# A change to a kernel

A Trainium2 kernel in raw Bass. Each change is traced through the code before it is run; then its result is given, and at the end why.

## The inputs

From the reference program:

~~~python
kernel_name = 'mk_perceiver_d4_seqx_r2_40ef1f'
~~~

The reference program's inputs, by name, type and shape:

~~~text
x: float32 [8, 64, 512]
ctx_1024: float32 [8, 512, 512]
mask_BxSxS2_ff0: float32 [8, 64, 512]
L0_xattn_Wq: float32 [512, 512]
L0_xattn_bq: float32 [512]
L0_xattn_Wk: float32 [512, 512]
L0_xattn_bk: float32 [512]
L0_xattn_Wv: float32 [512, 512]
L0_xattn_bv: float32 [512]
L0_xattn_Wo: float32 [512, 512]
L0_xattn_bo: float32 [512]
L0_attn_w_qkv: float32 [1536, 512]
L0_attn_w_proj: float32 [512, 512]
L0_ffn_ln_scale: float32 [512]
L0_ffn_ln_bias: float32 [512]
L0_ffn_gate_w: float32 [8, 512]
L0_ffn_Wg: float32 [8, 512, 1024]
L0_ffn_Wu: float32 [8, 512, 1024]
L0_ffn_Wd: float32 [8, 1024, 512]
L0_ffn_sWg: float32 [512, 1024]
L0_ffn_sWu: float32 [512, 1024]
L0_ffn_sWd: float32 [1024, 512]
L1_xattn_Wq: float32 [512, 512]
L1_xattn_Wk: float32 [512, 512]
L1_xattn_Wv: float32 [512, 512]
L1_xattn_Wo: float32 [512, 512]
L1_xattn_pre_g: float32 [512]
L1_xattn_pre_b: float32 [512]
L1_xattn_ln_g: float32 [512]
L1_xattn_ln_b: float32 [512]
L1_attn_in_proj_W: float32 [4096, 512]
L1_attn_in_proj_b: float32 [4096]
L1_attn_conv_w: float32 [1024, 4]
L1_attn_conv_b: float32 [1024]
L1_attn_dyn_W: float32 [96, 1024]
L1_attn_dyn_b: float32 [96]
L1_attn_dt_c: float32 [32]
L1_attn_selB_W: float32 [64, 1024]
L1_attn_selC_W: float32 [64, 1024]
L1_attn_seldt_W: float32 [32, 1024]
L1_attn_beta_W: float32 [32, 1024]
L1_attn_beta_b: float32 [32]
L1_attn_rg_W: float32 [32, 1024]
L1_attn_rg_b: float32 [32]
L1_attn_ug_W: float32 [32, 1024]
L1_attn_ug_b: float32 [32]
L1_attn_Q_W: float32 [2048, 1024]
L1_attn_out_W: float32 [512, 1024]
L1_attn_D: float32 [1024]
L1_attn_rms_w: float32 [512]
L1_attn_gn_w: float32 [1024]
L1_attn_gn_b: float32 [1024]
L1_ffn_gate_W: float32 [512, 4]
L1_ffn_gate_b: float32 [4]
L1_ffn_W1: float32 [4, 512, 512]
L1_ffn_b1: float32 [4, 512]
L1_ffn_g1: float32 [4, 512]
L1_ffn_be1: float32 [4, 512]
L1_ffn_W2: float32 [4, 512, 512]
L1_ffn_b2: float32 [4, 512]
L1_ffn_g2: float32 [4, 512]
L1_ffn_be2: float32 [4, 512]
L2_xattn_Wq: float32 [512, 512]
L2_xattn_bq: float32 [512]
L2_xattn_Wk: float32 [512, 512]
L2_xattn_bk: float32 [512]
L2_xattn_Wv: float32 [512, 512]
L2_xattn_bv: float32 [512]
L2_attn_ln1_g: float32 [2, 512]
L2_attn_ln1_b: float32 [2, 512]
L2_attn_wq: float32 [2, 512, 512]
L2_attn_bq: float32 [2, 512]
L2_attn_wk: float32 [2, 512, 512]
L2_attn_bk: float32 [2, 512]
L2_attn_wv: float32 [2, 512, 512]
L2_attn_bv: float32 [2, 512]
L2_attn_wo: float32 [2, 512, 512]
L2_attn_bo: float32 [2, 512]
L2_attn_ln2_g: float32 [2, 512]
L2_attn_ln2_b: float32 [2, 512]
L2_attn_w1: float32 [2, 512, 2048]
L2_attn_b1: float32 [2, 2048]
L2_attn_w2: float32 [2, 2048, 512]
L2_attn_b2: float32 [2, 512]
L2_attn_lnf_g: float32 [512]
L2_attn_lnf_b: float32 [512]
L2_ffn_Wg: float32 [512, 8]
L2_ffn_W1: float32 [8, 512, 2048]
L2_ffn_W2: float32 [8, 2048, 512]
L3_xattn_Wq: float32 [512, 512]
L3_xattn_bq: float32 [512]
L3_xattn_Wk: float32 [512, 512]
L3_xattn_bk: float32 [512]
L3_xattn_Wv: float32 [512, 512]
L3_xattn_bv: float32 [512]
L3_xattn_Wo: float32 [512, 512]
L3_xattn_bo: float32 [512]
L3_attn_Wq: float32 [512, 512]
L3_attn_bq: float32 [512]
L3_attn_Wk: float32 [512, 512]
L3_attn_bk: float32 [512]
L3_attn_Wv: float32 [512, 512]
L3_attn_bv: float32 [512]
L3_attn_Wo: float32 [512, 512]
L3_attn_bo: float32 [512]
L3_attn_W1: float32 [512, 2048]
L3_attn_b1: float32 [2048]
L3_attn_W2: float32 [2048, 512]
L3_attn_b2: float32 [512]
L3_attn_g1: float32 [512]
L3_attn_beta1: float32 [512]
L3_attn_g2: float32 [512]
L3_attn_beta2: float32 [512]
L3_ffn_gate_w: float32 [32, 512]
L3_ffn_gate_b: float32 [32]
L3_ffn_w1: float32 [32, 513, 2048]
L3_ffn_w2: float32 [32, 2049, 512]
~~~

## The kernel

This version passes the check below. Parts that the changes do not touch are left out, as marked.

~~~python
from contextlib import ExitStack, contextmanager
import numpy as np
import concourse.bass as bass
from concourse import mybir
F32 = mybir.dt.float32
ACT = mybir.ActivationFunctionType
ALU = mybir.AluOpType
X = mybir.AxisListType.X
P = 128
B, S, D = 8, 64, 512
N = B * S
T = N // P
C = D // P
SK = 512
KC = SK // P
# ... lines 16 to 24 left out
    def at(self, n):
        return self.sem, self.base + n
# ... lines 27 to 32 left out
class Chain:
# ... lines 34 to 41 left out
    def end(self):
        assert not self.per or self.n == self.per, (self.n, self.per)
class Machine:
# ... lines 45 to 51 left out
        self.ident = self.sb("identity", [P, P])
# ... lines 53 to 65 left out
        self.ps = ctx.enter_context(nc.psum_tensor("banks", [P, 8, 512], F32))
# ... lines 67 to 100 left out
    def block(self, *credits):
        for s in self.marks.values():
            s.base = s.made
        if credits:
            with self.nc.Block() as b:
                @b.gpsimd
                def _(pool):
                    for signal, n in credits:
# ... lines 109 to 114 stand in the diff
        @block.gpsimd
        def _(pool):
            step = Chain(pool, made)
            step(pool.memset(m.ident[:], 0.0))
            step(pool.affine_select(out=m.ident[:], in_=m.ident[:], compare_op=ALU.not_equal, fill=1.0,
# ... lines 120 to 127 left out
def start_loads(sp, ahead):
    for signal, *pairs in (ahead if isinstance(ahead, list) else [ahead] if ahead else []):
        for dst, src in pairs:
            sp.dma_start(dst, src).then_inc(*signal.up(16))
def send(block, ahead):
    if ahead:
        @block.sync
        def _(sp):
            start_loads(sp, ahead)
def normalise(m, dst, src, eps, dstT=None, scale=None, bias=None, ahead=None, vectors=None, again=None, once=None,
              by_step=False):
    summed, ready, rooted = m.sig("moments_step"), m.sig("variance_ready"), m.sig("rstd_ready")
    normed, turned = m.sig("tile_normed"), m.sig("turned")
    with m.block() as block:
        send(block, ahead)
        landed = (vectors.sem, vectors.made) if vectors else None
        def take(eng, c):
            out, bank = dstT[:, c, :], m.ps[:, c, :]
            if by_step:
                out, bank = out.rearrange("p (s b) -> p b s", b=B), bank.rearrange("p (b s) -> p b s", b=B)
            eng.wait_ge(*turned.at(c + 1))
            if eng is m.nc.scalar:
                m.nc.scalar.activation(out, bank, ACT.Identity, bias=0.0 if bias is None else bias[:, c:c + 1],
# ... lines 151 to 158 left out
        def _(dve):
# ... lines 160 to 173 left out
            for t in range(T):
                ins = dve.tensor_scalar(dst[:, t, :], src[:, t, :], m.mv[:, t, 0:1], m.rstd[:, t:t + 1],
                                        ALU.subtract, ALU.mult)
                if dstT is not None:
                    ins.then_inc(*normed.up())
# ... lines 179 to 193 left out
                pool.wait_ge(*ready.at(2))
                pool.wait_ge(*rooted.at(1))
                pool.tensor_tensor(m.rstd_once[:], m.den_once[:], m.minus_half[:], ALU.pow).then_inc(*rooted.up())
# ... lines 197 to 202 stand in the diff
                            pe.wait_ge(*normed.at(t + 1))
                        ins = pe.transpose(m.ps[:, c, t * P:(t + 1) * P], dst[:, t, c * P:(c + 1) * P], m.ident[:])
                    ins.then_inc(*turned.up())
# ... lines 206 to 211 left out
def linear_features(m, outs, kchunks=C, sent=None, ahead=None, beside=None, on_pool=None):
# ... lines 213 to 216 left out
    with m.block() as block:
        first = (sent.sem, sent.made) if sent else landed[0].at(16)
        @block.sync
        def _(sp):
# ... lines 221 to 223 left out
            start_loads(sp, ahead)
# ... lines 225 to 303 left out
class HalfNorm:
# ... lines 305 to 310 left out
        self.ready, self.rooted, self.normed = m.sig("half_var_ready"), m.sig("half_rstd_ready"), m.sig("half_normed")
        self.turned, self.taken = m.sig("half_turned"), m.sig("half_turned_taken")
# ... lines 313 to 338 left out
    def scaled(self, dve, half):
        m = self.m
        dve.wait_ge(*self.rooted.at(half + 1))
        for t in (2 * half, 2 * half + 1):
            dve.tensor_scalar(self.n[:, t, :], self.src[:, t, :], m.mv[:, t, 0:1], m.rstd2[:, t, 0:1],
                              ALU.subtract, ALU.mult).then_inc(*self.normed.up())
# ... lines 345 to 350 left out
    def turn(self, pe, half):
        m = self.m
        for c in range(C):
            for i in range(2):
                t = 2 * half + i
                if c == 0:
                    pe.wait_ge(*self.normed.at(t + 1))
# ... lines 358 to 361 left out
    def take(self, act, half):
# ... lines 363 to 365 left out
        for c in range(C):
# ... lines 367 to 369 left out
            bank = m.ps[:, self.banks[(2 * half + c // 2) % len(self.banks)], (c % 2) * 256:(c % 2) * 256 + 256]
            if self.by_step:
                out = m.yT[:, c, :].rearrange("p (s b) -> p b s", b=B)[:, 4 * half:4 * half + 4, :]
                bank = bank.rearrange("p (b s) -> p b s", b=4)
            act.activation(out, bank, ACT.Identity,
                           bias=0.0 if self.bias is None else self.bias[:, c:c + 1],
                           scale=1.0 if self.scale is None else self.scale[:, c:c + 1]).then_inc(*self.taken.up())
class HalfFeatures:
# ... lines 378 to 385 left out
    def product_of(self, pe, q):
# ... lines 387 to 389 left out
        _, w, _, _, landed = self.outs[o]
# ... lines 391 to 395 left out
        for k in range(C):
            if n == 0:
                pe.wait_ge(*self.norm.taken.at(C * half + k + 1))
# ... lines 399 to 401 left out
    def take(self, eng, q):
# ... lines 403 to 408 left out
        dst, _, bias, f, _ = self.outs[o]
        if not mine and self.norm.vectors:
            eng.wait_ge(self.norm.vectors.sem, self.norm.vectors.made)
        out, bank = dst[:, mm, 256 * half:256 * half + 256], m.ps[:, self.banks[q % len(self.banks)], 0:256]
        eng.wait_ge(*self.product.at(q + 1))
        if mine:
            eng.activation(out, bank, f, bias=0.0 if bias is None else bias[:, mm:mm + 1]).then_inc(*self.taken_a.up())
        elif bias is None:
            eng.tensor_copy(out, bank).then_inc(*self.taken_v.up())
        else:
            eng.tensor_scalar(out, bank, bias[:, mm:mm + 1], None, ALU.add).then_inc(*self.taken_v.up())
def tokens_then_features(m, dst, srcT, w, kchunks, brow, add, there, norm, outs=None, also=None, ahead=None,
# ... lines 421 to 425 left out
    with m.block() as block:
        @block.sync
        def _(sp):
            start_loads(sp, ahead)
# ... lines 430 to 434 left out
        def _(pe):
# ... lines 436 to 462 left out
                norm.turn(pe, 0)
            if feats:
# ... lines 465 to 470 stand in the diff
                for q in range(EARLY, 2 * feats.G):
                    feats.product_of(pe, q)
# ... lines 473 to 510 left out
def norm_then_features(m, norm, outs, ahead=None, on_pool=None):
    step_s = m.sig("norm_step")
    feats = HalfFeatures(m, outs, norm, (6, 7, 0, 1), share=True)
    with m.block() as block:
# ... lines 515 to 520 stand in the diff
                feats.product_of(pe, q)
        @block.scalar
        def _(act):
# ... lines 524 to 562 left out
def cross_attention(m, oT, qT, hd, scale, wkb, wvb, ctxT, kbias=None, vcol=None, mask=None, clip=None, knorm=None,
                    ahead=None, inside=None, head=None):
    J = D // hd // 2
# ... lines 566 to 574 left out
    projected, k_taken, v_taken, q_spread = s("kv_projected"), s("k_taken"), s("v_taken"), s("q_spread")
# ... lines 576 to 582 left out
    split = not knorm
    PROD = 14
    wmixed, mixed, multiplied, copied = s("weights_mixed"), s("ctx_mixed"), s("quarters_product"), s("quarters_copied")
    offset, joined, pstep = s("quarters_offset"), s("quarters_joined"), s("mix_step")
# ... lines 587 to 590 left out
    with m.local(inside=inside, kT=[P, 2, C, SK], v=[P, 2, KC, D], qs=[P, 2, C, S],
                 pr=[P, R, SK], prT=[P, RP, KC, P], sc=[P, 2, SK if pre else 1], col=[P, 2, J, 4],
                 extra=[P, max(few, 1), SK if few else 1], extraT=[P, C if knorm else 1, SK if knorm else 1],
                 wsum=[P, 2, 5, 2, MIX if split else 1], csum=[P, 2, 3, 2, MIX if split else 1],
                 part=[P, 3, 2, MIX if split else 1], bsum=[P, 2]) as \
            (kT, v, qs, pr, prT, sc, col, extra, extraT, wsum, csum, part, bsum), \
            m.block((o_taken, 1), (turned_taken, TBN), *([(multiplied, 1), (joined, 4)] if split else [])) as block:
        ps = m.ps
# ... lines 599 to 605 left out
        def halves(bank):
            return ps[:, bank, :].rearrange("p (r n) -> p r n", r=2)
        def run(eng, body, per=0, steps=vstep):
            with repeat(eng, B // 2 - 1) as i:
# ... lines 610 to 612 left out
                if per:
                    step.end()
# ... lines 615 to 618 left out
        def _(sp):
            if head:
                start_loads(sp, head_loads[:2])
            if knorm:
                sp.dma_start(extra[:], m.d["ctx"][0]).then_inc(*tok_landed.up(16))
            if head:
                start_loads(sp, head_loads[2:])
# ... lines 626 to 635 stand in the diff
            if mask is not None:
                load_mask(0, 0)
            def body(b, par, last, _):
                if mask is not None and not (last and par == 1):
                    sp.wait_ge(*max_ready.at(J * b + 1))
                    load_mask(b + 1, 1 - par)
                if not last:
                    sp.wait_ge(*(multiplied.at(PROD * b + 1) if split else projected.at(UN * b + UN)))
                    sp.dma_start(ctxT[:, par], m.d["ctxT"][b + 2]).then_inc(*ctx_landed[par].up(16))
                    if knorm:
                        sp.wait_ge(*k_turned.at(C * b + 2 * C))
                        sp.dma_start(extra[:], m.d["ctx"][b + 2]).then_inc(*tok_landed.up(16))
            if split:
# ... lines 649 to 651 left out
        def _(pool):
# ... lines 653 to 662 left out
            def offsets(b, par, kind, step):
# ... lines 664 to 668 left out
                for i in range(2):
                    pool.wait_ge(*joined.at(done + i + 1))
# ... lines 671 to 693 left out
        def _(pe):
            def unit(b, par, u, first=False):
# ... lines 696 to 699 left out
                if u < 2:
                    if not first:
                        pe.wait_ge(*v_taken.at(KC * b + u - 1))
                elif u < C + 2:
                    pe.wait_ge(*k_taken.at(C * b + u - 1))
                else:
                    pe.wait_ge(*v_taken.at(KC * b + u - C - 1))
# ... lines 707 to 715 left out
            def quarter_product(b, par, n):
# ... lines 717 to 731 left out
                else:
                    pe.wait_ge(*joined.at(8 * b + 4 * kind + (i + 3 if i < 2 else i)))
# ... lines 734 to 739 left out
            def turn_context(b, c, first=False):
                if c == 0:
                    pe.wait_ge(*kn_ready.at(b + 1))
                if not (first and c == 0):
                    pe.wait_ge(*kn_taken.at(C * b + c))
                for k in range(KC):
                    ins = pe.transpose(ps[:, 7, k * P:(k + 1) * P], extra[:, k, c * P:(c + 1) * P], m.ident[:])
                ins.then_inc(*k_turned.up())
            def await_scores(b, g, first=False):
                if not first:
                    pe.wait_ge(*exp_done.at(J * b + G * g))
                if g == 0:
                    pe.wait_ge(*q_spread.at(b + 1))
                    if split and not first:
                        pe.wait_ge(*joined.at(8 * b))
                    else:
                        pe.wait_ge(*k_taken.at(C * b + C))
            def scores(par, g):
                for r in range(G):
                    rows = slice(hd * r, hd * r + hd)
                    for half in range(2):
                        c = 2 * g + half
                        ins = pe.matmul(ps[S * half:S * half + S, 2 + r, :], qs[rows, par, c, :], kT[rows, par, c, :],
# ... lines 763 to 768 stand in the diff
                    feats.product_of(pe, q)
                    if q >= feats.G:
                        turn_context(0, q - feats.G, True)
                pe.wait_ge(*feats.taken_a.at(feats.G))
                pe.wait_ge(*feats.taken_v.at(feats.G))
            elif knorm:
                for c in range(C):
                    turn_context(0, c, True)
            pe.wait_ge(*w_landed.at(2 * here))
            for u in range(UN):
                unit(0, 0, u, True)
# ... lines 780 to 788 stand in the diff
                pe.wait_ge(*turned_taken.at(TBN + J * b + G * g + G))
                if g == 0:
                    pe.wait_ge(*(joined.at(8 * b + 4) if split else v_taken.at(KC * b + KC)))
                    pe.wait_ge(*o_taken.at(b + 1))
                for half in range(2):
                    c = 2 * g + half
                    for k in range(KC):
                        for r in range(G):
                            rows = slice(hd * r, hd * r + hd)
                            ins = pe.matmul(ps[rows, 6, c * S:(c + 1) * S], v[:, par, k, c * P + hd * r:c * P + hd * r + hd],
                                            prT[:, G * g + r, k, S * half:S * half + S],
                                            start=(k == 0), stop=(k == KC - 1))
                ins.then_inc(*attended.up())
            def body(b, par, last, _):
                end = last and par == 1
                for j in range(J):
                    n = J * b + j
                    if j + 2 == G:
                        await_scores(b, 1)
                    elif j + 2 == J and not end:
# ... lines 809 to 811 left out
                    for k in range(KC):
                        ins = pe.transpose(ps[:, TB[j % 2], k * P:(k + 1) * P], pr[:, j % R, k * P:(k + 1) * P],
                                           m.ident[:])
# ... lines 815 to 817 left out
                    elif j + 2 == J and not end:
                        scores(1 - par, 0)
                    if not end and split:
                        for n in quarters_of(j):
                            quarter_product(b, par, n)
                    elif not end:
                        for u in range(U * j, U * j + U):
                            unit(b + 1, 1 - par, u)
                            if knorm and not last and u >= C:
# ... lines 827 to 832 stand in the diff
            def spread(b, par, first=False):
                if not first:
                    act.wait_ge(*scored.at(2 * b - 1))
# ... lines 836 to 841 left out
            def copy_quarters(b, par, n):
# ... lines 843 to 846 left out
                if i == 0:
                    act.wait_ge(*joined.at(8 * b + 4 * kind + 4))
# ... lines 849 to 856 left out
            def take_context(b, c, first=False):
                act.wait_ge(*k_turned.at(C * b + c + 1))
                if c == 0 and not first:
                    act.wait_ge(*projected.at(UN * b - UN + C))
                act.activation(extraT[:, c, :], ps[:, 7, :], ACT.Identity, bias=knorm[1][:, c:c + 1],
                               scale=knorm[0][:, c:c + 1]).then_inc(*kn_taken.up())
            def power(b, par, j):
                act.wait_ge(*max_ready.at(J * b + j + 1))
# ... lines 865 to 868 left out
            def divide(b, par, j):
                act.wait_ge(*inverted.at(J * b + j + 1))
                act.activation(pr[:, j % R, :], pr[:, j % R, :], ACT.Copy, scale=col[:, par, j, 3:4])\
                   .then_inc(*scaled.up())
            if head:
                norm.take(act, 0)
                norm.take(act, 1)
                for q in range(2 * feats.G):
                    feats.take(act, q)
                    if q >= feats.G:
                        take_context(0, q - feats.G, True)
                act.wait_ge(*feats.taken_v.at(feats.G))
            elif knorm:
                for c in range(C):
                    take_context(0, c, True)
# ... lines 884 to 895 stand in the diff
                    if j == 0 and not end:
                        spread(b + 1, 1 - par)
                    if j + 2 < J:
                        power(b, par, j + 2)
                    elif not end:
                        power(b + 1, 1 - par, j + 2 - J)
                    if not end and split:
                        for n in quarters_of(j):
                            copy_quarters(b, par, n)
                    elif not end:
                        for u in range(U * j, U * j + U):
                            if u < C:
                                take_k(b + 1, 1 - par, u)
                            elif knorm and not last:
                                take_context(b + 2, u - C)
                    if j + 2 < J:
                        divide(b, par, j + 2)
                    elif not end:
                        divide(b + 1, 1 - par, j + 2 - J)
            run(act, body)
        @block.vector
        def _(dve):
            def norm_context(b, step):
                dve.wait_ge(*tok_landed.at(16 * b + 16))
                for k in range(KC):
                    ins = dve.bn_stats(m.stats[:, k, :], extra[:, k, :])
                step(ins)
                dve.memset(m.den[:], 0.0)
                for k in range(KC):
                    ins = dve.bn_aggr(m.mv[:, k, :], m.stats[:, k, :])
                step(ins)
                dve.tensor_scalar(m.den[:], m.mv[:, :, 1], 1e-5, None, ALU.add).then_inc(*var_ready.up())
                dve.wait_ge(*rooted.at(b + 1))
                for k in range(KC):
                    ins = dve.tensor_scalar(extra[:, k, :], extra[:, k, :], m.mv[:, k, 0:1], m.rstd[:, k:k + 1],
                                            ALU.subtract, ALU.mult)
                ins.then_inc(*kn_ready.up())
            def row_max(b, par, j, step, first=False):
                dve.wait_ge(*scored.at(2 * b + j // G + 1))
                src = ps[:, 2 + j % G, :]
                if pre and not first:
                    dve.wait_ge(*exp_done.at(J * b + j - 1))
# ... lines 938 to 947 left out
            def invert(b, par, j):
                dve.wait_ge(*exp_done.at(J * b + j + 1))
                dve.reciprocal(col[:, par, j, 3:4], col[:, par, j, 2:3]).then_inc(*inverted.up())
            def take_v(b, par, r):
                dve.wait_ge(*projected.at(UN * b + C + r + 1))
                dve.tensor_copy(v[:, par, r, :], ps[:, r % 2, :]).then_inc(*v_taken.up())
            def join_quarters(b, par, n):
# ... lines 955 to 964 left out
                dve.tensor_tensor(target(kind, 1 - par, keys, cols), halves(n % 2), part[:, which], ALU.add)\
                   .then_inc(*joined.up())
# ... lines 967 to 977 left out
            if knorm:
                norm_context(0, step)
# ... lines 980 to 985 stand in the diff
                row_max(0, 0, j, step, True)
# ... lines 987 to 994 stand in the diff
                    dve.wait_ge(*turned.at(J * b + j + 1))
                    dve.tensor_copy(prT[:, j % RP, :, :], ps[:, TB[j % 2], :].rearrange("p (k n) -> p k n", k=KC))\
                       .then_inc(*turned_taken.up())
                    if j + 2 < J:
                        row_max(b, par, j + 2, step)
                    elif not end:
                        row_max(b + 1, 1 - par, j + 2 - J, step)
                    if j == 0 and knorm and not last:
                        norm_context(b + 2, step)
                    if not end and split:
                        for n in quarters_of(j):
                            join_quarters(b, par, n)
                    elif not end:
# ... lines 1008 to 1010 left out
                    if j + 2 < J:
                        invert(b, par, j + 2)
                    elif not end:
                        invert(b + 1, 1 - par, j + 2 - J)
# ... lines 1015 to 1022 left out
            run(dve, body, 2 * ((2 if pre else 1) * J + (2 if knorm else 0)))
def attention(m, z, qT, kT, wv, wo, v_sent, out_sent, scale, vrow=None, orow=None, clip=None, bound=None, custom=False,
              ahead=None, inside=None, norm=None, feats=None, rope=None):
    H, hd, R, H2 = 16, 32, 4, 8
    W = hd if custom else hd + 1
    s = m.sig
    scored, scores_taken, centred, powered = s("self_scored"), s("self_scores_taken"), s("self_centred"), s("self_exp")
    v_done, v_taken, v_ready = s("self_values"), s("self_values_taken"), s("self_value_extras")
    turned, turned_taken, attended, normed = s("self_turned"), s("self_turned_taken"), s("self_attended"), s("self_normed")
    o_turned, o_taken, product, added, step_s = s("self_o_turned"), s("self_o_taken"), s("self_product"), s("self_added"), s("self_step")
    with m.local(inside=inside, sc=[P, 2, H, S], prT=[P, 2, H2, P], v=[P, B, H2, W], o=[P, 2, D], oT=[P, 2, C, P], col=[P, T, 4, H],
                 vbias=[P, H2, hd], edge=[P, S], mix=[P, D]) as (sc, prT, v, o, oT, col, vbias, edge, mix), \
            m.block() as block:
        ps = m.ps
# ... lines 1037 to 1045 left out
        def _(pool):
# ... lines 1047 to 1053 left out
            if vrow is not None:
                pool.wait_ge(v_sent.sem, v_sent.made)
                for q in range(2):
                    rows = slice(64 * q, 64 * q + 64)
                    if q or not custom:
                        pool.wait_ge(*v_ready.at(q + (0 if custom else 1)))
# ... lines 1060 to 1063 left out
        def _(pe):
# ... lines 1065 to 1083 left out
            def turn_probs(t, g):
                if g == 0:
                    pe.wait_ge(*powered.at(t + 1))
                if t == 0 and g == 0:
                    pe.wait_ge(*v_taken.at(1))
                else:
                    pe.wait_ge(*turned_taken.at(2 * t + g))
                for i in range(R):
                    pair = sc[:, t % 2, 8 * g + 2 * i:8 * g + 2 * i + 2, :].rearrange("p h n -> p (h n)")
                    ins = pe.transpose(ps[:, 4, i * P:(i + 1) * P], pair, m.ident[:])
                ins.then_inc(*turned.up())
            def attend(t):
                pe.wait_ge(*turned_taken.at(2 * t + 2))
                if t:
                    pe.wait_ge(*normed.at(t))
                else:
                    pe.wait_ge(*v_taken.at(T))
                    if not custom:
# ... lines 1102 to 1109 left out
                if custom:
                    for side in range(2):
                        for q in range(2):
                            keys = slice(64 * q, 64 * q + 64)
                            ins = pe.matmul(ps[S * side:S * side + S, 5 + q, 256:512], m.ones[keys, 0:S],
# ... lines 1115 to 1123 stand in the diff
            def project(t):
                pe.wait_ge(*o_taken.at(t + 1))
                if t == 0:
# ... lines 1127 to 1214 left out
        def _(dve):
# ... lines 1216 to 1243 left out
            def take_values(t):
# ... lines 1245 to 1247 left out
                if vrow is None:
                    dve.tensor_copy(dst, src).then_inc(*v_taken.up())
                else:
                    if t == 0:
                        dve.wait_ge(*v_ready.at(2 if custom else 3))
                    dve.tensor_tensor(dst, src, vbias[:].unsqueeze(1).to_broadcast([P, 2, H2, hd]), ALU.add)\
                       .then_inc(*v_taken.up())
# ... lines 1255 to 1264 left out
            def normalise_output(t):
# ... lines 1266 to 1269 left out
                if custom:
# ... lines 1271 to 1278 left out
                    dve.tensor_tensor(dst, part, spread(inverse), ALU.mult).then_inc(*normed.up())
# ... lines 1280 to 1284 left out
                dve.tensor_tensor(dst, raw[:, :, :, 0:hd], spread(inverse), ALU.mult).then_inc(*normed.up())
# ... lines 1286 to 1337 left out
def L0_xattn_and_attn(m):
# ... lines 1339 to 1342 left out
    with m.local(qT=[P, C, N], oT=[P, C, N], w=[P, C, D], bo=[P, D], b=[P, 3, C],
# ... lines 1344 to 1360 left out
        tokens_then_features(m, m.x, oT, w, C, bo[:], m.x, out_sent, HalfNorm(m, m.x, m.y, 1e-5),
                             [(qT, wkb, None, ACT.Identity, qk_sent), (kT, wvb, None, ACT.Identity, qk_sent)],
                             ahead=[(qk_sent, (wkb[:], d["L0_attn_w_q"]), (wvb[:], d["L0_attn_w_k"]), (bound[:], d["causal"])),
                                    (v_sent, (wv, d["L0_attn_w_v"]))], on_pool=slots_cleared)
        attention(m, m.x, qT, kT, wv, w, v_sent, out_sent, 32 ** -0.5, clip=100.0, bound=bound[:], custom=True,
                  ahead=(out_sent, (w[:], d["L0_attn_w_proj"])))
def L3_xattn(m, chunks, bo):
# ... lines 1368 to 1372 left out
    with m.local(b=[P, 3, C]) as (b,):
# ... lines 1374 to 1377 left out
        cross_attention(m, oT, qT, 32, 32 ** -0.5, wkb, wvb, ctxT, b[:, 1, :], b[:, 2, :],
                        ahead=(out_sent, (w, d["L3_xattn_Wo"])), inside=slots(7, 13))
    return oT, w, out_sent
def L0_ffn(m):
# ... lines 1382 to 1425 left out
    with m.local(ring=[P, R, C * F], gw=[P, C, E], gws=[P, 2, C, E], ln=[P, 2, C], before=[P, E, E], place=[P, E]) as \
# ... lines 1427 to 1446 left out
        with m.local(hs=[P, FC, N], xt=[P, 2, D], xT=[P, 2, C, P], sg=[P, 2, HALF], h=[P, F], hT=[P, FC, P], o=[P, 2, D],
# ... lines 1448 to 1512 left out
            def _(pe):
# ... lines 1514 to 1548 left out
                def turn_x(p):
                    pe.wait_ge(*x_landed[p % 2].at(16 * (p // 2 + 1)))
                    if p:
                        pe.wait_ge(*x_taken.at(p))
# ... lines 1553 to 1564 stand in the diff
                    pe.wait_ge(*x_taken.at(p + 1))
                    for kind, (name, signal) in enumerate((("Wg", gate_done), ("Wu", lift_done))):
                        for slot in group:
# ... lines 1568 to 1584 left out
                    for half in range(len(group)):
# ... lines 1586 to 1588 left out
                        for i in range(4):
                            c = 4 * half + i
                            ins = pe.transpose(ps[:, 4 + half, i * P:(i + 1) * P], h[:, c * P:(c + 1) * P], m.ident[:])
# ... lines 1592 to 1792 left out
def L1_xattn(m, big, rmsw, attn_loads):
# ... lines 1794 to 1796 left out
    with m.local(inside=big, qT=[P, C, N], oT=[P, C, N], w=[P, C, D], pre=[P, 2, C], ln=[P, 2, C], rows=[P, 2, D],
# ... lines 1798 to 1813 left out
        cross_attention(m, oT, qT, 64, 1.0 / temp, wkb, wvb, ctxT, clip=10000.0 * temp, inside=big[:, used:],
                        knorm=(pre[:, 0, :], pre[:, 1, :]), ahead=(out_sent, (w, d["L1_xattn_Wo"])), head=head)
        L1_xattn_output(m, oT, w, out_sent, ln, rows[:, 0, :], wvb, wkb, ctxT[:, 0], qT, rmsw, attn_loads)
def L1_xattn_output(m, oT, w, out_sent, ln, grow, rowsn, lnT, part, gelu, rmsw, attn_loads):
# ... lines 1818 to 1820 left out
    turned, taken, product, gelu_done, step_s = s("tile_turned"), s("tile_taken"), s("tile_product"), s("tile_gelu"), s("tile_step")
    with m.block() as block:
        ps = m.ps
        send(block, attn_loads)
        @block.tensor
        def _(pe):
            def turn(t):
                pe.wait_ge(*scaled.at(t + 1))
                if t >= 2:
                    pe.wait_ge(*taken.at(t - 1))
                for c in range(C):
                    ins = pe.transpose(ps[:, 4 + t % 2, c * P:(c + 1) * P], rowsn[:, t, c * P:(c + 1) * P], m.ident[:])
                ins.then_inc(*turned.up())
            def multiply(t):
                pe.wait_ge(*taken.at(t + 1))
# ... lines 1836 to 1841 left out
            for t in range(T):
                for c in range(C):
                    ins = pe.transpose(ps[:, t, c * P:(c + 1) * P], oT[:, c, t * P:(t + 1) * P], m.ident[:])
# ... lines 1845 to 1848 left out
            multiply(0)
            turn(2)
            multiply(1)
# ... lines 1852 to 1857 stand in the diff
        def _(act):
            def take(t):
                act.wait_ge(*turned.at(t + 1))
# ... lines 1861 to 1863 left out
                ins.then_inc(*taken.up())
# ... lines 1865 to 1930 left out
        ps = m.ps
# ... lines 1932 to 2086 left out
def L2_xattn_and_attn(m, first, gw, gate_sent, disp, next_loads):
# ... lines 2088 to 2092 left out
    turned, taken, attended, o_taken, step_s = s("pair_turned"), s("pair_turned_taken"), s("pair_attended"), s("pair_attended_taken"), s("pair_step")
    biased, o_turned = s("pair_bias_scored"), s("pair_output_turned")
    with m.local(qT=[P, C, N], w=[P, C, D], w2=[P, C, D], b=[P, 2, C], bv=[P, D],
# ... lines 2096 to 2106 left out
        linear_features(m, [(q2T, None, w2, qT, None, ACT.Identity)], sent=k_sent,
                        ahead=context(1) + [(vectors, (w[:], d["L2_xattn_Wv"]))])
        with m.local(pr=[P, 2, SK], prT=[P, 2, KC, P], o=[P, 2, D],
# ... lines 2110 to 2120 left out
            def _(pe):
# ... lines 2122 to 2136 left out
                def turn_probs(t):
                    pe.wait_ge(*powered.at(t + 1))
                    if t >= 2:
                        pe.wait_ge(*taken.at(t - 1))
# ... lines 2141 to 2144 left out
                def attend(t):
                    pe.wait_ge(*ctx_landed[t % 2].at(16 * (t // 2)))
                    pe.wait_ge(*taken.at(t + 1))
# ... lines 2148 to 2199 left out
            def _(dve):
# ... lines 2201 to 2207 left out
                def take_probs(t):
                    dve.wait_ge(*turned.at(t + 1))
                    dve.tensor_copy(prT[:, t % 2, :, :], ps[:, 2 + t % 2, :].rearrange("p (k n) -> p k n", k=KC))\
                       .then_inc(*taken.up())
# ... lines 2212 to 2247 left out
def L2_attn(m, n, first, over_ctx, wv, wo, xattn_bv, xattn_sent, gw, gate_sent, disp, next_loads):
# ... lines 2249 to 2255 left out
    with m.local(qkh=[P, FF // P, N], cols=[P, 2, 6, C], rows=[P, 2, 3, D], b1c=[P, 2, FF // P], bound=[P, S]) as \
# ... lines 2257 to 2262 left out
        tokens_then_features(
# ... lines 2264 to 2266 left out
            ahead=[(q_sent, *small[0][0:4], (bound[:], d["strided"]), (wq, d[names[0]("wq")]), (wk, d[names[0]("wk")])),
                   (v_sent, (wv[:], d[names[0]("wv")]), *small[0][6:9]), (small_sent[0], *small[0][4:6], small[0][9]),
                   (small_sent[1], *small[1][0:6], small[1][9])])
        for i in range(2):
            second_sent = transformer_layer(m, z, n, names[i], ACT.Gelu, q, k, qkh, up, wb, wv, wo[:], cols[:, i], rows[:, i],
                                            b1c[:, i, :], small_sent[i], v_sent, bound=bound[:])
            if i == 0:
                g = names[1]
                tokens_then_features(
# ... lines 2276 to 2278 left out
                    ahead=[(q_sent, (wq, d[g("wq")]), (wk, d[g("wk")])), (v_sent, (wv[:], d[g("wv")]), *small[1][6:9])])
# ... lines 2280 to 2288 left out
        self.before = [s.made for s in self.landed]
# ... lines 2290 to 2298 left out
def L3_attn(m, chunks, gate_loads, bo):
# ... lines 2300 to 2310 left out
    with m.local(n=[P, T, D], cols=[P, 6, C], rows=[P, 3, D], b1c=[P, 16]) as (n, cols, rows, b1c):
        small = small_loads(d, names, cols, rows, b1c[:])
        with m.local(inside=slots(7, 1), trig=[P, 2, S], perm=[P, P]) as (trig, perm):
            oT, wx, x_out_sent = L3_xattn(m, chunks, bo)
            tokens_then_features(
# ... lines 2316 to 2318 left out
                ahead=[(q_sent, *small[0:4], (wq, d[names("wq")]), (wk, d[names("wk")])),
                       (small_sent, *small[4:6], small[9], (perm, d["rope_turn"]), (trig, d["rope_trig"])),
                       (v_sent, (wv, d[names("wv")]), *small[6:9])])
        second_sent = transformer_layer(m, z, n, names, ACT.Relu, q, k, qkh, wa, wb, wv, wo, cols, rows, b1c, small_sent, v_sent,
                                        scratch=slots(0, 5), ahead=[gate_loads], rope=(perm, trig, small_sent))
        tokens_then_features(m, m.x, qkh, wb, 16, rows[:, 2, :], m.x, second_sent, HalfNorm(m, m.x, m.y, 1e-5), also=z,
                             ahead=[chunks.load(i) for i in range(12)], late=[[chunks.load(12 + i), chunks.load(16 + i)] for i in range(4)])
def L2_last_tokens(m, z, hT, w, bias, lnf, there, lnf_sent, gw, gate_sent, disp, ahead):
# ... lines 2327 to 2331 left out
    with m.local(stats=[P, T, 6], mv=[P, T, 2], den=[P, T], rstd=[P, T]) as (stats, mv, den, rstd), m.block() as block:
        ps = m.ps
        send(block, ahead)
        @block.tensor
        def _(pe):
# ... lines 2337 to 2340 left out
            def gate(half):
                pe.wait_ge(*norm.taken.at(C * half + C))
# ... lines 2343 to 2348 left out
            for t in range(T - 1):
                tokens(t)
            norm.turn(pe, 0)
# ... lines 2352 to 2357 stand in the diff
        def _(act):
            norm.take(act, 0)
            norm.take(act, 1)
# ... lines 2361 to 2402 left out
def L2_ffn(m, first, before, earlier, place, disp, w1_landed):
# ... lines 2404 to 2411 left out
    up_done, gelu_done, turned, taken = s("switch_up"), s("switch_gelu"), s("switch_turned"), s("switch_turned_taken")
    down_done, o_taken, combined = s("switch_down"), s("switch_o_taken"), s("switch_combined")
    with m.local(xT=[P, C, E, SL], cmbT=[P, PAIRS, N], second=[P, 4, C, 512], wb=[P, 2, 4, 4, D], hq=[P, 2, 512], hT=[P, 4, 512],
# ... lines 2415 to 2417 left out
        ps = m.ps
# ... lines 2419 to 2440 left out
        def _(pe):
# ... lines 2442 to 2452 left out
            def turn(p, g):
                n = 4 * p + g
                pe.wait_ge(*gelu_done.at(n + 1))
                if n:
                    pe.wait_ge(*taken.at(n))
                for i in range(4):
                    ins = pe.transpose(ps[:, 2, i * P:(i + 1) * P], hq[:, g % 2, i * P:(i + 1) * P], m.ident[:])
                ins.then_inc(*turned.up())
            def down(p, g):
                pe.wait_ge(*taken.at(4 * p + g + 1))
# ... lines 2463 to 2471 left out
            def combine(p):
                pe.wait_ge(*o_taken.at(p + 1))
                if p == 0:
                    pe.wait_ge(*c_taken.at(PAIRS))
# ... lines 2476 to 2485 stand in the diff
                    ins = pe.matmul(ps[:, t, c * P:(c + 1) * P], m.y[:, t, c * P:(c + 1) * P],
                                    disp[:, t, :, t * 16:(t + 1) * 16], start=True, stop=True)
                ins.then_inc(*gathered.up())
            for p in range(PAIRS):
                for t in range(T):
                    for i in range(2):
                        ins = pe.matmul(ps[HALF * i:HALF * i + HALF, 4 + p, t * P:(t + 1) * P], disp[:, t, 2 * p + i, :],
                                        m.ident[:], start=True, stop=True)
# ... lines 2494 to 2524 left out
        def _(dve):
# ... lines 2526 to 2561 left out
            for p in range(PAIRS):
                for g in range(4):
                    dve.wait_ge(*turned.at(4 * p + g + 1))
                    dve.tensor_copy(hT[:, g, :], ps[:, 2, :]).then_inc(*taken.up())
# ... lines 2566 to 2583 left out
def L3_ffn(m, chunks, vectors, gw, gb, b1c, b2c, fold):
# ... lines 2585 to 2598 left out
    with m.local(kept=[P, 2, S], mT=[P, C, E, B], keb=[P, groups + 1, S], b2r=[P, D], h=[P, FC, B4], mine=[P, 2, C, B4],
# ... lines 2600 to 2602 left out
        ps = m.ps
# ... lines 2604 to 2617 left out
        def _(pe):
# ... lines 2619 to 2622 left out
                                    start=(c == 0), stop=(c == C - 1))
            ins.then_inc(*scored.up())
            pe.wait_ge(*b2_repeated.at(1))
# ... lines 2626 to 2631 stand in the diff
            for t in range(T):
                for half in range(2):
                    rows = slice(64 * half, 64 * half + 64)
                    ins = pe.matmul(ps[E * t:E * t + E, 2 + half, :], keptT[rows, t, :], m.y[rows, t, :], start=True, stop=True)
            ins.then_inc(*merged.up())
            for half in range(2):
                pe.wait_ge(*(merged_a if half else merged_v).at(1))
                for c in range(C):
                    ins = pe.transpose(ps[:, 2 + half, c * P:(c + 1) * P], both[:, half, c * P:(c + 1) * P], m.ident[:])
                ins.then_inc(*m_turned.up())
            for e in range(E):
# ... lines 2643 to 2656 left out
                for n in range(4):
                    ins = pe.transpose(ps[:, 1, n * P:(n + 1) * P], hq[:, n * P:(n + 1) * P], m.ident[:])
# ... lines 2659 to 2836 left out
class Fillers:
# ... lines 2838 to 2843 left out
        self.before = [x.made for x in self.landed]
        self.done, self.taken = m.sig("filler_product"), m.sig("filler_taken")
# ... lines 2846 to 2868 left out
    def product(self, pe, x):
        f, i = self.units[x]
        job, ps, m = self.jobs[f], self.m.ps, self.m
        if i == 0:
            pe.wait_ge(self.landed[f % self.SLOTS].sem, self.target[f])
        if x >= 3:
            pe.wait_ge(self.taken.sem, self.taken0 + x - 2)
        bank = ps[:, 5 + x % 3, :]
# ... lines 2877 to 2883 left out
    def take(self, act, x):
        f, i = self.units[x]
        job, bank = self.jobs[f], self.m.ps[:, 5 + x % 3, :]
        act.wait_ge(self.done.sem, self.done0 + x + 1)
        if job[0] == "key":
            c = job[1]
            act.activation(self.pairs[:, 4 + i, c, :], bank, ACT.Identity,
                           bias=self.inb[:, 8 * (1 + i) + c:8 * (1 + i) + c + 1]).then_inc(*self.taken.up())
        else:
            act.activation(self.qv[:, job[2], job[1], :], bank, ACT.Copy).then_inc(*self.taken.up())
    def wait_taken(self, eng, x):
        eng.wait_ge(self.taken.sem, self.taken0 + x + 1)
def L1_values(m, qv, u, wv, vectors, small, sel, mean, vecs, convw, inb, fill):
    d, NC, NS = m.d, 8, small.NS
    s = m.sig
    small_sent, product, taken = s("small_sent"), s("value_product"), s("value_taken")
    convolved, activated, step_s, summed = s("convolved"), s("u_ready"), s("conv_step"), s("small_product")
    v = qv[:, 0]
    with m.block() as block:
        ps = m.ps
# ... lines 2904 to 2915 left out
        def _(pe):
            def values(n):
                if n >= 4:
                    pe.wait_ge(*taken.at(n - 3))
# ... lines 2920 to 2940 left out
        def _(act):
# ... lines 2942 to 2944 left out
            for n in range(NC):
                act.wait_ge(*product.at(n + 1))
                act.activation(v[:, n, :], ps[:, 4 + n % 4, :], ACT.Identity, bias=inb[:, n:n + 1]).then_inc(*taken.up())
# ... lines 2948 to 2951 left out
        def _(dve):
# ... lines 2953 to 2955 left out
            for c in range(NC):
                dve.wait_ge(*taken.at(c + 1))
# ... lines 2958 to 2981 left out
        ps = m.ps
# ... lines 2983 to 3149 left out
def L1_outputs(m, pairs, u, qv, quantT, sel, tmp, vecs, inb, mean, zw, fill, ow, out_sent, gw, gate_sent, loads,
# ... lines 3151 to 3154 left out
    z_done, z_taken, centred, out_ready, out_done = s("z_product"), s("z_taken"), s("group_centred"), s("out_ready"), s("out_product")
# ... lines 3156 to 3163 left out
    with m.block() as block:
        ps = m.ps
# ... lines 3166 to 3173 left out
        def _(pe):
# ... lines 3175 to 3181 left out
            def gates(n):
# ... lines 3183 to 3185 left out
                if n >= 4:
                    pe.wait_ge(*z_taken.at(n - 3))
# ... lines 3188 to 3195 left out
            def gate(half):
                pe.wait_ge(*norm.taken.at(C * half + C))
                for t in (2 * half, 2 * half + 1):
                    for c in range(C):
# ... lines 3200 to 3205 stand in the diff
                fill.product(pe, x)
                outputs(2 * i + 2)
                outputs(2 * i + 3)
            for n in range(NC):
                gates(n)
                if n in (3, NC - 1):
# ... lines 3212 to 3217 stand in the diff
                    product(c, t)
            for t in range(T):
                for c in range(FIRST, NC):
# ... lines 3221 to 3228 left out
        def _(act):
            def take_z(n):
                act.wait_ge(*z_done.at(n + 1))
                act.activation(z[:, n, :], ps[:, 4 + n % 4, :], ACT.Silu, bias=inb[:, 3 * NC + n:3 * NC + n + 1])\
                   .then_inc(*z_taken.up())
# ... lines 3234 to 3251 left out
        def _(dve):
# ... lines 3253 to 3291 left out
            for c in range(NC):
                part = y[:, c, :].rearrange("p (s b) -> p s b", b=B)
                step(dve.tensor_tensor(part, part, by_chunk(one)[:, c, :].unsqueeze(1).to_broadcast([P, S, B]), ALU.mult))
                dve.wait_ge(*z_taken.at(c + 1))
# ... lines 3296 to 3435 left out
~~~

## The check

Each version is built for the chip and then run in the instruction-level simulator with its race detector on. The run must end, and the outputs must be finite and agree with the reference within bounds. A version can fail by a data race, a semaphore race, a deadlock, NaN or inf, wrong values, a read of memory that it has not written, or a refusal by the build. The simulator fills memory that was never written with NaN and refuses most reads of bytes that still belong to an earlier tile. The race detector takes semaphore waits and drains, with what follows from them, as order. Queue order serves between TensorE's matmuls and transposes, except in the row-tile case below; on another engine it does not order a compute instruction's write after an earlier compute instruction's read, whatever the distance. It also counts as data races, when nothing orders them, two engines on one PSUM bank and 32-partition quadrant, reads included; two matmuls from different row tiles of one tiling mode into one bank and quadrant; and two Pool instructions in which different Q7 cores both read or both write the same 16 partitions, the cores being counted from each operand's start partition. A wait on an engine's compute instruction covers its earlier compute instructions. Most reads of SBUF or PSUM bytes last written under another tensor's name are refused, padding included.

## Change 1, to the kernel above

~~~diff
--- before.py
+++ after.py
@@ -109,6 +109,9 @@
                         pool.sem_inc(*signal.up(n))
         with self.nc.Block() as b:
             yield b
+def run_idle(m, pe, bank, n):
+    for _ in range(n):
+        pe.matmul(m.ps[:, bank, 0:P], m.ident[:], m.ident[:], start=True, stop=True)
 def constants(m):
     made, x_landed = m.sig("constants_made"), m.sig("x_landed")
     with m.block() as block:
@@ -197,6 +200,7 @@
         if dstT is not None:
             @block.tensor
             def _(pe):
+                run_idle(m, pe, 4, 20)
                 for c in range(C):
                     for t in range(T):
                         if c == 0:
@@ -465,6 +469,7 @@
                 for q in range(EARLY):
                     feats.product_of(pe, q)
             else:
+                run_idle(m, pe, 6, 14)
                 pe.wait_ge(*norm.taken.at(C))
             norm.turn(pe, 1)
             if feats:
@@ -515,6 +520,7 @@
         send(block, ahead)
         @block.tensor
         def _(pe):
+            run_idle(m, pe, 7, 20)
             norm.turn(pe, 0)
             norm.turn(pe, 1)
             for q in range(2 * feats.G):
@@ -626,10 +632,10 @@
             sp.dma_start(ctxT[:, 1], m.d["ctxT"][1]).then_inc(*ctx_landed[1].up(16))
             if head:
                 sp.wait_ge(*feats.product.at(2 * feats.G))
-            start_loads(sp, ahead)
             if knorm:
                 sp.wait_ge(*k_turned.at(C))
                 sp.dma_start(extra[:], m.d["ctx"][1]).then_inc(*tok_landed.up(16))
+            start_loads(sp, ahead)
             def load_mask(b, par):
                 for half in range(2):
                     sp.dma_start(extra[64 * half:64 * half + 64, par, :], mask[b]).then_inc(*mask_landed[par].up(16))
@@ -763,6 +769,7 @@
                                         start=True, stop=True)
                 ins.then_inc(*scored.up())
             if head:
+                run_idle(m, pe, 7, 20)
                 norm.turn(pe, 0)
                 norm.turn(pe, 1)
                 for q in range(2 * feats.G):
@@ -780,9 +787,8 @@
                 if u == C + 1:
                     await_scores(0, 0, True)
                     scores(0, 0)
-            if knorm:
-                for c in range(C):
-                    turn_context(1, c)
+                if knorm and u >= C:
+                    turn_context(1, u - C)
             if split:
                 pe.wait_ge(*v_taken.at(KC))
             def attend(b, par, g):
@@ -827,6 +833,9 @@
                                 turn_context(b + 2, u - C)
                     if j % G == G - 1:
                         attend(b, par, j // G)
+                    if end and j + 1 < J:
+                        pe.wait_ge(*v_taken.at(KC * B))
+                        run_idle(m, pe, 0, 6)
             run(pe, body)
         @block.scalar
         def _(act):
@@ -884,12 +893,14 @@
             spread(0, 0, True)
             for u in range(C):
                 take_k(0, 0, u)
+            if knorm:
+                take_context(1, 0)
+                take_context(1, 1)
             for j in range(2):
                 power(0, 0, j)
                 divide(0, 0, j)
-            if knorm:
-                for c in range(C):
-                    take_context(1, c)
+                if knorm:
+                    take_context(1, 2 + j)
             def body(b, par, last, _):
                 end = last and par == 1
                 for j in range(J):
@@ -980,6 +991,8 @@
             if head:
                 for q in range(2 * feats.G):
                     feats.take(dve, q)
+            if knorm:
+                norm_context(1, step)
             take_v(0, 0, 0)
             take_v(0, 0, 1)
             for j in range(2):
@@ -987,8 +1000,6 @@
                 invert(0, 0, j)
             take_v(0, 0, 2)
             take_v(0, 0, 3)
-            if knorm:
-                norm_context(1, step)
             def body(b, par, last, step):
                 end = last and par == 1
                 for j in range(J):
@@ -1115,9 +1126,10 @@
                                             v[keys, 2 * t + side, :, :].rearrange("p i n -> p (i n)"), start=True, stop=True)
                 ins.then_inc(*attended.up())
             def turn_output(t):
-                pe.wait_ge(*normed.at(t + 1))
                 if t:
                     pe.wait_ge(*added.at(t))
+                run_idle(m, pe, 7, ((12, 24, 8, 10) if custom else (8, 16, 0, 0))[t])
+                pe.wait_ge(*normed.at(t + 1))
                 for c in range(C):
                     ins = pe.transpose(ps[:, 7, c * P:(c + 1) * P], o[:, t % 2, c * P:(c + 1) * P], m.ident[:])
                 ins.then_inc(*o_turned.up())
@@ -1553,12 +1565,14 @@
                     for c in range(C):
                         ins = pe.transpose(ps[:, 7, c * P:(c + 1) * P], xt[:, p % 2, c * P:(c + 1) * P], m.ident[:])
                     ins.then_inc(*x_turned.up())
+                run_idle(m, pe, 7, 6)
                 pe.wait_ge(*made.at(2))
                 gate()
                 for n in range(4):
                     shared_up(n)
                     if n == 1:
                         rank()
+                run_idle(m, pe, 7, 30)
                 pe.wait_ge(*hs_ready.at(4))
                 turn_x(0)
                 for p, group in enumerate(GROUPS):
@@ -1852,6 +1866,8 @@
             turn(3)
             multiply(2)
             multiply(3)
+            pe.wait_ge(*taken.at(T))
+            run_idle(m, pe, 4, 14)
             norm.turn(pe, 0)
             norm.turn(pe, 1)
         @block.scalar
@@ -2352,6 +2368,7 @@
             tokens(T - 1)
             pe.wait_ge(gate_sent.sem, gate_sent.made)
             gate(0)
+            run_idle(m, pe, 6, 16)
             norm.turn(pe, 1)
             gate(1).then_inc(*scored.up())
         @block.scalar
@@ -2476,10 +2493,12 @@
                 for t in range(T):
                     pe.matmul(ps[:, 4 + t, :], cmbT[:, p, t * P:(t + 1) * P], o[:, p % 2, :],
                               start=(p == 0), stop=(p == PAIRS - 1)).then_inc(*combined.up())
+            run_idle(m, pe, 5, 16)
             pe.wait_ge(*chosen.at(1))
             for t in range(T):
                 ins = pe.matmul(ps[:, 1, t * E:(t + 1) * E], earlier[:], one[:, t, :], start=True, stop=True)
             ins.then_inc(*counted.up())
+            run_idle(m, pe, 5, 8)
             pe.wait_ge(*dispatched.at(1))
             for t in range(T):
                 for c in range(C):
@@ -2626,6 +2645,7 @@
             for c in range(C):
                 ins = pe.transpose(ps[:, 7, c * P:(c + 1) * P], b2r[:, c * P:(c + 1) * P], m.ident[:])
             ins.then_inc(*b2_turned.up())
+            run_idle(m, pe, 6, 8)
             pe.wait_ge(*kept_ready.at(1))
             pe.transpose(ps[:, 1, 0:P], kept[:].rearrange("p h s -> p (h s)"), m.ident[:]).then_inc(*k_turned.up())
             pe.wait_ge(*kt_taken.at(1))
@@ -3200,6 +3220,7 @@
                         ins = pe.matmul(ps[:, 7, 4 * t:4 * t + 4], m.yT[:, c, t * P:(t + 1) * P], gw[:, c, :],
                                         start=(c == 0), stop=(c == C - 1))
                 return ins
+            run_idle(m, pe, 4, 20)
             outputs(0)
             outputs(1)
             for i, x in enumerate(range(left, last)):
@@ -3212,6 +3233,8 @@
                     i = n // 4
                     pe.wait_ge(*summed.at(i + 1))
                     pe.matmul(ps[:, i, 0:CB], mean[:], one, start=True, stop=True).then_inc(*meaned.up())
+            pe.wait_ge(*z_taken.at(5))
+            run_idle(m, pe, 4, 20)
             pe.wait_ge(out_sent.sem, out_sent.made)
             for c in range(FIRST):
                 for t in range(T):
~~~

### Trace

1. Inventory, in diff order.
- `run_idle`: new helper, n matmuls of `m.ident` by itself into columns 0:128 of a named bank, no increment.
- `normalise`: 20 into bank 4.
- `tokens_then_features`: 14 into bank 6, only without feats.
- `norm_then_features`: 20 into bank 7.
- `cross_attention`, sync: `start_loads(sp, ahead)` moves behind the knorm load of `extra`.
- `cross_attention`, PE head: 20 into bank 7.
- `cross_attention`, PE prologue: `turn_context(1, ...)` moves into the unit loop.
- `cross_attention`, PE body: when `end and j + 1 < J`, a wait on `v_taken.at(KC * B)` and 6 into bank 0.
- `cross_attention`, scalar: `take_context(1, ...)` is spread around power and divide.
- `cross_attention`, vector: `norm_context(1, step)` moves ahead of `take_v`.
- `attention`: the `normed` wait moves behind idle matmuls in bank 7.
- `L0_ffn`: bank 7, twice. `L1_xattn_output`: `taken.at(T)`, then bank 4. `L2_last_tokens`: bank 6. `L2_ffn`: bank 5, twice. `L3_ffn`: bank 6. `L1_outputs`: bank 4, twice, the second after `z_taken.at(5)`.

2. Helper legality. Operands are fp32 SBUF [128,128], output 128 fp32 columns = 512 bytes in one 2 KiB bank. The Trainium skill's PSUM page allows one bank per matmul. `m.ident` is filled in `constants`, in its own block. In `normalise` the useful banks are `m.ps[:, c, :]`, c = 0..3, so bank 4 has no reader there. Legal.

3. `tokens_then_features`. Does bank 6 still hold `turn(pe, 0)` data? The default `HalfNorm` banks are left out, so this cannot be settled from the print. In `norm_then_features` the 20 matmuls precede every other PE write in the block, and bank 7 is next filled by a product with feats banks (6, 7, 0, 1). That one closes.

4. Sync move, knorm case. `sp` first waits for `feats.product.at(2 * feats.G)`, then `k_turned.at(4)`, loads `extra`, then loads `ahead`. `k_turned` 4 comes from `turn_context(0, 0..3)`, which depends on `kn_ready` 1 and on `kn_taken` 1..3, none of them fed by `ahead`. No cycle; the feats wait still precedes the weight load.

5. Knorm prologue by hand (C = KC = 4, UN = 8).
- DVE: `norm_context(1)` waits for `tok_landed` 32, the load behind `k_turned` 4. `kn_ready` 1 precedes those turns, so the earlier reads of `m.mv` and `extra` are ordered before the rewrites.
- PE: units 0..4 need at most `k_taken` 3. `turn_context(1, 0)` needs `kn_ready` 2 and `kn_taken` 4. Unit 5 needs `k_taken` 4; then scores(0, 0), then `turn_context(1, 1)` on `kn_taken` 5.
- ACT: `take_context(1, 0)` waits for `k_turned` 5 and `projected` 4, so the K units have finished; it gives `kn_taken` 5. The next gives 6.
- DVE: `take_v` 0 and 1 need `projected` 5 and 6. Row max 0 needs `scored` 1, then invert 0.
- PE: unit 6 needs `v_taken` 1; `turn_context(1, 2)` needs `kn_taken` 6. ACT passes power 0 and divide 0, then takes `k_turned` 7. Unit 7 needs `v_taken` 2; the last turn needs `kn_taken` 7.
- ACT power 1 and divide 1 need row max 1 and invert 1, both reachable. `k_turned` 8 arrives, and `take_v` 2 and 3 follow.
Every wait is met. The Pool lines that answer `rooted` are left out; the printed order gives no cycle.

6. The new body wait: `pe.wait_ge(*v_taken.at(KC * B))` with KC * B = 4 * 8 = 32 beyond the block's base. Who increments `v_taken`? The printed increment is in `take_v`, one per call. With knorm, the prologue gives 4 and seven further batches give 28, total 32, all for values PE projected earlier. The wait is met there, and bank 0 has had its last value copied.

7. The same wait without knorm. It is guarded only by `end and j + 1 < J`, not by knorm. `split = not knorm` is then True. `L3_xattn` calls `cross_attention(m, oT, qT, 32, ...)` with no knorm, so J = 512 // 32 // 2 = 8 and the condition holds for j = 0..6 of the last batch. Does `v_taken` reach 32 in split mode?
- Prologue: `take_v(0, 0, 0..3)` gives 4, matching `if split: pe.wait_ge(*v_taken.at(KC))`.
- Body: the first branch is `if not end and split:` with `join_quarters(b, par, n)`; the value-taking branch is the `elif not end:`, which split never enters.
- `join_quarters` ends in `.then_inc(*joined.up())`. Its other lines are partly left out, but `attend` confirms the accounting: `joined.at(8 * b + 4) if split else v_taken.at(KC * b + KC)`.
- Block credits are `o_taken`, `turned_taken`, `multiplied` and `joined`; `v_taken` gets none.
So the count stays at 4 while PE waits for 32.

8. Consequence in split mode, b = 7, j = 0. PE issues its transpose and later scores, then reaches the new wait. It stops in its in-order stream, so the transposes for j = 2 and after and the last `attend` are never issued. DVE waits for `turned`, ACT for later scores or attended output, and the block never closes. First, middle and last idle groups share the fault; j = 0 already stops. No schedule escapes it.

9. `attention`. For t = 0, are values still being read from bank 7? `attend(0)` waits for `v_taken.at(T)`. For t > 0, `added.at(t)` follows the projection that needed `o_taken`, so the prior bank 7 turn has been read. The real transposes still wait for `normed`. Closed as far as printed.

10. Others. `L1_outputs`: ACT reads bank 4 for n = 0 and n = 4; `z_taken.at(5)` covers both. `L1_xattn_output`: `taken.at(T)` covers all readers of bank 4 in turn(t). `L2_ffn`: the idle runs come before the disp products into bank 5 and before `combine` accumulates. `L0_ffn`, `L2_last_tokens` and `L3_ffn`: bank 7 or 6 readers before the idle runs are partly left out, so nothing is shown either way.

11. Ranking. The partly hidden bank uses are only possible faults. The wait for 32 in split cross-attention, against a count that ends at 4, is certain and lies in ordinary calls of the kernel. The forecast is a hang of TensorE at the last batch of the first split cross-attention.

Verdict before the run: it deadlocks (chance of passing: 4 in 100).

### Result

The version deadlocked.

~~~text
DeadlockException: Deadlock detected!
simulate(): machine quiescent with 43 timeline(s) still parked — deadlock:
  core 0 I-1313: parked on SemWait { wait: SyncWait { sync_type: semaphore, id: 125, ant_name: Some("v_taken_27"), wait_mode: sem_ge_imm, wait_value: Some(32), wait_reg: None }, receive_overhead_ns: 29 }
  core 0 I-1756: parked on SemWait { wait: SyncWait { sync_type: semaphore, id: 128, ant_name: Some("max_ready_30"), wait_mode: sem_ge_imm, wait_value: Some(60), wait_reg: None }, receive_overhead_ns: 8 }
[cut]
~~~

## Trying a fix

Step 7 found it: I-1313 is TensorE's new wait for `v_taken_27` at 32, which split mode never supplies. I-1756's 60 fits `power` at b = 7, j = 3 (8 * 7 + 3 + 1), downstream; the message is cut. A repair needs split mode's own clearance of bank 0, counted by `joined`.

~~~diff
--- before.py
+++ after.py
@@ -835,5 +835,5 @@
                         attend(b, par, j // G)
                     if end and j + 1 < J:
-                        pe.wait_ge(*v_taken.at(KC * B))
+                        pe.wait_ge(*(joined.at(8 * B - 4) if split else v_taken.at(KC * B)))
                         run_idle(m, pe, 0, 6)
             run(pe, body)
~~~

Four credits plus eight joins in each of seven batches make 60, the count that the last `attend` already awaits, so it is reachable before batch 7 needs TensorE. The joins read `halves(n % 2)`, so the last likely also clears bank 0; the product waits on left-out lines decide that. The knorm wait stays. The remaining risk is idle runs in banks 6 and 7 whose readers are partly hidden and which the deadlock may have masked. Chance of passing: 83 in 100.

The patched version passed the check.

The pass confirms that the `joined` wait is met in split mode and that no hidden fault showed; the patched version was not run on a chip. The patch cures the hang and keeps every idle group. "the last `attend`" holds only for its `g == 0` call in the last batch. That the joins clear bank 0 rests partly on left-out lines, as the forecast's "likely" says. No other printed wait needs mending.

## Why change 1 failed

The deciding rule is code arithmetic: a wait above the highest count that its semaphore can reach is never met. Before the change, `attend` picked its count by mode, with `joined` if `split` and `v_taken` otherwise, and no idle matmul followed. A chip would hang too (not run), which the Trainium skill's page on debugging hangs lists as an unsatisfiable wait.

The trace in hindsight. The forecast was right, and step 7 decided it. Step 8 has false details. "the transposes for j = 2 and after" should be j = 1 and after, as TensorE stops at the end of j = 0. "issues its transpose and later scores" is wrong: with four 32-row groups, `j + 2 == G` first holds at j = 2. "ACT for later scores or attended output" should be `max_ready`, likely in `power`. Steps 3, 9 and 10 rest partly on left-out bank uses. The patched version kept those idle matmuls and passed, which settles these doubts for the simulator only. Its pass also bears out the knorm prologue of step 5 there.

To carry over. When a wait is added to code shared by two modes, count in each mode the increments that its semaphore can get without anything that has to come after the wait; here `split` moved the body's increments from `v_taken` to `joined`.
